# A change to a kernel

A Trainium2 kernel in raw Bass. Each change is traced through the code before it is run; then its result is given, and at the end why.

## The inputs

From the reference program:

~~~python
kernel_name = 'mk_gnn_ffn_d1_gnn_r8_b8a4d5'
~~~

The reference program's inputs, by name, type and shape:

~~~text
x: float32 [1250, 768]
src: int32 [41250]
dst: int32 [41250]
L0_gnn_W1: float32 [768, 768]
L0_gnn_att_src1: float32 [768]
L0_gnn_att_dst1: float32 [768]
L0_gnn_b1: float32 [768]
L0_gnn_W2: float32 [768, 768]
L0_gnn_att_src2: float32 [768]
L0_gnn_att_dst2: float32 [768]
L0_gnn_b2: float32 [768]
L0_ffn_Wqkv: float32 [768, 2304]
L0_ffn_Wproj: float32 [768, 768]
L0_ffn_Wrouter: float32 [768, 8]
L0_ffn_W1: float32 [8, 768, 384]
L0_ffn_W2: float32 [8, 384, 768]
L0_ffn_ln1_g: float32 [768]
L0_ffn_ln1_b: float32 [768]
L0_ffn_ln2_g: float32 [768]
L0_ffn_ln2_b: float32 [768]
~~~

## The kernel

This version passes the check below. Parts that the changes do not touch are left out, as marked.

~~~python
import numpy as np
import concourse.bass as bass
from concourse import mybir
from contextlib import ExitStack
N = 1250
P = 125
T = N // P
D = 768
KD = D // 128
HALF = D // 2
EDGES = 41250
H = 12
# ... lines 13 to 21 left out
NG = N // GQ
# ... lines 23 to 25 left out
BANK = 512
S = 128
TILES = (2 * N + NE * (S - 1)) // S
# ... lines 29 to 43 left out
PACK = -(-N // 3)
# ... lines 45 to 67 left out
        self.eng, self.sem, self.base, self.turn, self.n = eng, sem, 0, 0, 0
    def did(self, ins):
        ins.then_inc(self.sem, 1)
        self.n += 1
# ... lines 72 to 74 left out
        self.base, self.n, self.turn, self.per = self.base + self.n, 0, i * per, per
# ... lines 76 to 78 left out
def build(nc, x, src, dst, gw1, gas1, gad1, gb1, gw2, gas2, gad2, gb2,
# ... lines 80 to 85 left out
    hid_d = nc.dram_tensor("hid_d", (N, D), f32).ap()
    xa_d = nc.dram_tensor("xa_d", (N, D), f32).ap()
    xn_d = nc.dram_tensor("xn_d", (N, D), f32).ap()
    xg_d = nc.dram_tensor("xg_d", (N, ROW), f32).ap()
    base = (nc.sbuf_base + 63) // 64 * 64
    top = [0]
    def put(name, shape, dt, at=None):
# ... lines 93 to 116 left out
    far = put("far", [P, FARS, N], bf16)
    esb = put("esb", [P, N], f32)
    LAT = top[0]
    lg2 = put("lg2", [P, 2, N], f32)
    cand = put("cand", [P, N], bf16)
# ... lines 122 to 124 left out
    assert top[0] <= FREE + 2 * 4 * KD * N + 32
    top[0] = FREE + 2 * (4 * KD * N + 16)
# ... lines 127 to 139 left out
    pthi = put("pthi", [P, 2, N], f32r, at=WAT)
    ptlo = put("ptlo", [P, 2, N], f32r, at=put.end)
    diag1 = put("diag1", [P, N], f32, at=WAT)
# ... lines 143 to 181 left out
    xthi = put("xthi", [128, KD, N], f32r, at=XT)
    xtlo = put("xtlo", [128, KD, N], f32r, at=put.end)
    VAT = put.end
    val = put("val", [P, H // 2, T, 128], f32, at=VAT)
    HEADS = put.end
    outt = put("outt", [128, H // 2, T * 128], f32, at=VAT)
    qst = put("qst", [128, 2, N], f32r, at=HEADS)
    q2 = put("q2", [128, 2, N], f32r, at=put.end)
    kst = put("kst", [128, 2, N], f32r, at=put.end)
    k2 = put("k2", [128, 2, N], f32r, at=put.end)
    raw = put("raw", [128, 2, N], f32, at=put.end)
# ... lines 193 to 200 left out
    zt = put("zt", [128, N], f32, at=put.end)
# ... lines 202 to 235 left out
    both = put("both", [P, T, NE], f32, at=put.end)
# ... lines 237 to 279 left out
    with ctx:
        ps = ctx.enter_context(nc.psum_tensor("ps", [128, 8 * BANK], f32))
        sems = {}
        def sem(name):
            if name not in sems:
                sems[name] = ctx.enter_context(nc.semaphore(name))
            return sems[name]
        def bank(b, rows=128, cols=BANK):
            return ps[0:rows, b * BANK:b * BANK + cols]
        def two(b, rows, cols):
            return ps[0:rows, b * BANK:(b + 2) * BANK].rearrange("p (a c) -> p a c", a=2)[:, :, 0:cols]
# ... lines 291 to 318 left out
        def split_act(act, n, stage, hi, chunks=range(KD)):
            for k in chunks:
                act.wait_ge(sem(f"w_in{k % 2}"), 16 * (KD // 2 * n + k // 2 + 1))
                act.activation(hi[:, k, :], stage[:, k % 2, :], ACT.Copy).then_inc(sem("w_hi"), 1)
# ... lines 323 to 327 left out
        def transposes2(pe, t):
# ... lines 329 to 334 left out
            for k in range(KD):
                at = k // 3 * BANK + k % 3 * P
                last = pe.transpose(ps[:, at:at + P], hin[:, u, k * 128:(k + 1) * 128], ident[0:P, 0:P])
# ... lines 338 to 357 left out
        def higher2(act, t):
            act.wait_ge(sem("tile_raw"), T + t + 3)
            act.wait_ge(sem("tile_y"), T + t + 1)
            act.activation(halves(txhi2[:, t % 2, :]), two(0, 128, 3 * P), ACT.Copy).then_inc(sem("tile_hi"), 1)
        def result2(act, t):
            act.wait_ge(sem("tile_y"), T + t + 3)
            act.wait_ge(sem("agg_sum"), T + 2)
            act.activation(halves(hhi[:, t, :]), two(4 + 2 * (t % 2), P, HALF), ACT.Copy).then_inc(sem("tile_yhi"), 1)
# ... lines 366 to 402 left out
        def broadcast2_pe(pe):
# ... lines 404 to 408 left out
            pe.matmul(bank(3, P, 125), ones[:, 0:P], diag1[:, 1125:N], start=True, stop=True)\
                .then_inc(sem("agg_esb_raw"), 1)
        def broadcast2_act(act):
            act.wait_ge(sem("agg_esb_raw"), 3)
            act.activation(halves(esb[:, 0:1000]), two(0, P, 500), ACT.Copy).then_inc(sem("agg_esb"), 1)
            act.activation(esb[:, 1000:1125], bank(2, P, 125), ACT.Copy).then_inc(sem("agg_esb"), 1)
            act.wait_ge(sem("agg_esb_raw"), 4)
            act.activation(esb[:, 1125:N], bank(3, P, 125), ACT.Copy).then_inc(sem("agg_esb"), 1)
# ... lines 417 to 424 left out
        def v_turn(pe, t):
# ... lines 426 to 430 left out
            for k in range(KD):
                at = (t % 2 * 2 + k // 3) * BANK + k % 3 * P
                last = pe.transpose(ps[:, at:at + P], vtin[:, t % 3, k * 128:(k + 1) * 128], ident[0:P, 0:P])
# ... lines 434 to 449 left out
        def v_higher(act, t):
            act.wait_ge(sem("tile_raw"), 2 * T + t + 3)
            act.activation(xthi[:, :, t * P:(t + 1) * P].rearrange("p (a k) c -> p a k c", a=2),
                           two(t % 2 * 2, 128, 3 * P).rearrange("p a (k c) -> p a k c", k=3), ACT.Copy).then_inc(sem("tile_hi"), 1)
        def v_out(act, t):
            act.wait_ge(sem("tile_y"), 2 * T + t + 3)
            act.activation(val[:, :, t, :].rearrange("p (a r) c -> p a r c", a=2),
                           two(4 + 2 * (t % 2), P, HALF).rearrange("p a (r c) -> p a r c", c=128), ACT.Copy)\
# ... lines 458 to 487 left out
        def turned(pe, n, t, u):
            pe.wait_ge(sem("agg_w"), t + (T * n + 1))
            pe.wait_ge(sem("agg_lo"), t + (T * n + 1))
            for s in range(T):
                at = (s // 4) * BANK + s % 4 * P
                last = pe.transpose(ps[0:P, at:at + P], lg2[:, u, s * P:(s + 1) * P], ident[0:P, 0:P])
# ... lines 494 to 504 left out
        def agg_pe(pe, n):
            def sums(t, u, steps=range(2 * T)):
                for i in steps:
# ... lines 508 to 519 left out
        def nine_act(act):
            act.wait_ge(sem("agg_esb_raw"), 1)
            act.activation(halves(esb[:, 0:1000]), two(4, P, 500), ACT.Copy).then_inc(sem("agg_esb"), 1)
            act.activation(esb[:, 1000:1125], bank(0, P, 125), ACT.Copy).then_inc(sem("agg_esb"), 1)
        def last_act(act):
            act.wait_ge(sem("agg_esb_raw"), 2)
            act.activation(esb[:, 1125:N], bank(1, P, 125), ACT.Copy).then_inc(sem("agg_esb"), 1)
# ... lines 527 to 533 left out
        def higher(act, n, t):
            act.wait_ge(sem("agg_raw"), t + (T * n + 3))
            act.wait_ge(sem("agg_sum"), t + (T * n + 1))
            act.activation(halves(pthi[:, t % 2, 0:1000]), two(0, P, 500), ACT.Copy).then_inc(sem("agg_hi"), 1)
            act.activation(pthi[:, t % 2, 1000:N], bank(2, P, 250), ACT.Copy).then_inc(sem("agg_hi"), 1)
        def distant(act, n, t):
# ... lines 540 to 543 left out
            act.activation(far[:, t % FARS, :], cnt[:, t, 0:N], ACT.Relu, scale=-FAR, bias=viol[0:P, 2:3]).then_inc(sem("far_ready"), 1)
# ... lines 545 to 565 left out
            dve.wait_ge(sem("far_ready"), T * n + t + 1)
            order.did(dve.tensor_tensor_reduce(cand[:, :], esb[:, :], far[:, t % FARS, :], 1.0, -FAR, ALU.subtract, ALU.max,
                                               zsum[:, t % 2, 2:3]))
        def shift_sum(dve, order, n, t):
            order.wait()
            order.did(dve.tensor_scalar(zsum[:, t % 2, 3:4], zsum[:, t % 2, 2:3], ed[:, t:t + 1], -1.0, ALU.add, ALU.mult))
        def shift(dve, order, n, t):
            order.wait()
            dve.scalar_tensor_tensor(zsum[:, t % 2, 0:1], zsum[:, t % 2, 3:4], SLOPE, zsum[:, t % 2, 3:4], ALU.mult, ALU.min)\
                .then_inc(sem("agg_m"), 1)
        def leaky(dve, n, t):
            dve.wait_ge(sem("agg_sl"), t + (T * n + 1))
            dve.scalar_tensor_tensor(lg2[:, t % 2, :], esb[:, :], ed[:, t:t + 1], lg2[:, t % 2, :], ALU.add, ALU.max)\
                .then_inc(sem("agg_l"), 1)
        def weigh(dve, n, t):
            dve.wait_ge(sem("agg_e"), t + (T * n + 1))
            dve.scalar_tensor_tensor(lg2[:, t % 2, :], lg2[:, t % 2, :], 1.0, cnt[:, t, 0:N], ALU.mult, ALU.mult,
                                     accum_out=wsum[:, t:t + 1]).then_inc(sem("agg_w"), 1)
        def lower(dve, n, t):
            dve.wait_ge(sem("agg_hi"), 2 * t + (2 * T * n + 2))
            dve.tensor_tensor(halves(ptlo[:, t % 2, 0:1000]), two(0, P, 500), halves(pthi[:, t % 2, 0:1000]).bitcast(f32), ALU.subtract)
            dve.tensor_tensor(ptlo[:, t % 2, 1000:N], bank(2, P, 250), pthi[:, t % 2, 1000:N].bitcast(f32), ALU.subtract)\
                .then_inc(sem("agg_lo"), 1)
        def ending(dve, order, n, t, finish):
            order.did(dve.reciprocal(zsum[:, t % 2, 5:6], wsum[:, t:t + 1]))
            dve.wait_ge(sem("agg_sum"), t + (T * n + 3))
            order.wait()
            finish(t, t % 2)
        def agg_dve(dve, order, n, before, finish, after):
            def maximum(t):
                far_max(dve, order, n, t)
                shift_sum(dve, order, n, t)
                shift(dve, order, n, t)
            def step(k):
                if k == 0:
                    lower(dve, n, 0)
                if k + 1 < T:
                    weigh(dve, n, k + 1)
                if 0 < k < T:
                    lower(dve, n, k)
                before(k)
                if 0 <= k - 2 < T:
                    ending(dve, order, n, k - 2, finish)
                if k + 2 < T:
                    leaky(dve, n, k + 2)
                after(k)
                if k + 3 < T:
                    maximum(k + 3)
            maximum(0)
            leaky(dve, n, 0)
            maximum(1)
            weigh(dve, n, 0)
            leaky(dve, n, 1)
            maximum(2)
            dve.wait_ge(sem("agg_w"), T * n + 1)
            for k in range(T + 3):
                step(k)
            dve.wait_ge(sem("agg_w"), T * (n + 1))
        PV0 = UNITS + RING
        PAIR = 2 * UNITS
        ROUGH_AT = ((3, 5, 7, 9, 11, 13, 15, 17, 19, 21), (6, 8, 10, 12, 14, 16, 17, 19, 21, 22))
        OUT_AT = ((9, 13, 19, 23), (8, 14, 19, 23))
        MAXIMA_AT = (23, 23)
        SET_M_AT = (23, 23)
# ... lines 630 to 636 stand in the diff
        def by_pool(j):
            return j % 5 in (0, 2, 4)
        def wait_lo(eng, p, e, j):
            n = UNITS * e + j
            pool = by_pool(j)
            each = sum(by_pool(k) == pool for k in range(PAIR))
            count = sum(by_pool(k) == pool for k in range(n + 1)) - sum(by_pool(k) == pool for k in range(n + 1, 0))
            eng.wait_ge(sem("pr_lo_pool" if pool else "pr_lo"), each * p + (count + 3))
        def attention_pe(pe):
            pe.sem_inc(sem("pv"), PV0)
            def project(p, between=None, ahead=None):
                pe.wait_ge(sem("wq_lo"), p + 2)
                if not isinstance(p, int):
                    pe.wait_ge(sem("m_set"), 4 * p)
                for m in range(2):
                    for c, (at, n) in enumerate(CHUNKS):
                        if m:
                            pe.wait_ge(sem("raw_set"), 6 * p + c + 1)
                            if c == 2 and ahead:
                                ahead()
                        for k in range(KD):
                            last = three(pe, bank(c, 128, n), wqhi[:, m, k, :], wqlo[:, m, k, :],
                                         xthi[:, k, at:at + n], xtlo[:, k, at:at + n], k == 0, k == KD - 1)
                        last.then_inc(sem("qk_raw"), 1)
                        if m == c == 0 and between:
# ... lines 662 to 668 stand in the diff
                    if e == 1:
# ... lines 670 to 678 stand in the diff
                for t in range(T):
                    at = (t // 4) * BANK + t % 4 * P
                    last = pe.transpose(ps[0:1, at:at + P], mcol[:, e, t:t + 1], ident[0:P, 0:P])
                last.then_inc(sem("m_raw"), 1)
            def scores(p, e, j):
                g, kp = j // 5, j % 5
                b, ago = place(e, j)
                pe.wait_ge(sem("exp"), PAIR * p + (UNITS * e + j - ago + 1 + 3))
                for z in range(2):
                    kt = 2 * kp + z
                    o = ps[0:P, (3 + b) * BANK + z * GQ:(3 + b) * BANK + (z + 1) * GQ]
                    pe.matmul(o, kst[:, e, kt * P:(kt + 1) * P], qst[:, e, g * GQ:(g + 1) * GQ],
                              start=True, stop=False)
                    last = pe.matmul(o, k2[:, e, kt * P:(kt + 1) * P], q2[:, e, g * GQ:(g + 1) * GQ],
                                     start=False, stop=True)
                last.then_inc(sem("st"), 1)
            def weighted(p, e, j):
                g, kp = j // 5, j % 5
                r = (UNITS * e + j) % RING
                wait_lo(pe, p, e, j)
                if kp == 0:
                    pe.wait_ge(sem("o_row"), 2 * NG * p + (NG * e + g + 1))
                    if not (isinstance(p, int) and p == H // 2 - 1 and NG * e + g >= NG + 2):
                        pe.wait_ge(sem("o_part"), 2 * NG * p + (NG * e + g + 1))
                if j == 0:
                    pe.wait_ge(sem("v_set"), 2 * p + e + 1)
                b = (6 + (NG * e + g) % 2) * BANK
                for z in range(2):
                    kt = 2 * kp + z
                    hi, lo = prhi[:, r, z * GQ:(z + 1) * GQ], prlo[:, r, z * GQ:(z + 1) * GQ]
                    pe.matmul(ps[:, b:b + GQ], vhi[:, e, kt, :], hi, start=kt == 0, stop=False)
                    pe.matmul(ps[0:HD, b:b + GQ], vlo[:, e, kt, :], hi, start=False, stop=False)
                    last = pe.matmul(ps[:, b:b + GQ], vhi[:, e, kt, :], lo, start=False, stop=kt == T - 1)
                last.then_inc(sem("pv"), 1)
            def start(p, e, between=lambda j: None):
                pe.wait_ge(sem("m_set"), 4 * p + (2 * e + 2))
                pe.wait_ge(sem("qk_split"), 2 * p + (e + 1))
                pe.wait_ge(sem("q2_set"), 2 * p + (e + 1))
                for j in range(LAG):
                    scores(p, e, j)
                    between(j)
            def head(p, e, other):
                for j in range(LAG, UNITS):
                    scores(p, e, j)
                    weighted(p, e, j - LAG)
                    if other is not None and j in ROUGH_AT[e]:
                        rough(*other, ROUGH_AT[e].index(j))
                    if other is not None and j == MAXIMA_AT[e]:
                        maxima(*other)
            def tail(p, e, js=range(UNITS - LAG, UNITS)):
                for j in js:
                    weighted(p, e, j)
            def pair(p, last):
                head(p, 0, (p, 1))
                if not last:
                    tail(p, 0, (UNITS - 3, UNITS - 2))
                    project(p + 1, lambda: tail(p, 0, (UNITS - 1,)), lambda: start(p, 1))
                    head(p, 1, (p + 1, 0))
                    start(p + 1, 0, lambda j: weighted(p, 1, UNITS - LAG + j))
                else:
                    start(p, 1, lambda j: weighted(p, 0, UNITS - LAG + j))
                    head(p, 1, None)
                    tail(p, 1)
            for i in range(T - 2):
                v_turn(pe, i + 1)
                v_half(pe, i // 2, i % 2)
            v_turn(pe, T - 1)
            v_half(pe, T // 2 - 1, 0)
            pe.wait_ge(sem("tile_lo"), 3 * T + 2)
            project(0)
            v_half(pe, T // 2 - 1, 1)
            for t in range(T):
                rough(0, 0, t)
                v_half(pe, (T + t) // 2, t % 2)
            maxima(0, 0)
            pe.wait_ge(sem("tile_yfree"), 3 * T + 2)
            start(0, 0)
            with pe.Fori(0, H // 2 - 1) as p:
                pair(p, False)
            pair(H // 2 - 1, True)
        def attention_act(act):
            def split_qk(p):
                act.wait_ge(sem("wq_in"), 32 * p + 32)
                if not isinstance(p, int) or p > 0:
                    act.wait_ge(sem("qk_raw"), 6 * p)
                act.activation(wqhi[:, :, :, :].rearrange("p m k c -> p (m k c)"),
                               wqst[:, :, :, :].rearrange("p m k c -> p (m k c)"), ACT.Copy).then_inc(sem("wq_hi"), 1)
            def set_raw(p, chunks=range(6)):
                if (not isinstance(p, int) or p > 0) and chunks[0] == 0:
                    act.wait_ge(sem("qk_split"), 2 * p)
                for j in chunks:
                    m, c = j // 3, j % 3
                    at, n = CHUNKS[c]
                    act.wait_ge(sem("qk_raw"), 6 * p + (j + 1))
                    act.activation(raw[:, m, at:at + n], bank(c, 128, n), ACT.Copy).then_inc(sem("raw_set"), 1)
            def set_k(p, e):
                r = 64 * e
                act.wait_ge(sem("raw_set"), 6 * p + 6)
                act.wait_ge(sem("q_hi"), 2 * p + e + 1)
# ... lines 778 to 786 stand in the diff
            def numerators(p, e, g):
                act.wait_ge(sem("pv"), PAIR * p + (UNITS * e + 5 * g + 5 + PV0))
                if e == g == 0:
                    act.wait_ge(sem("v_set"), 2 * p + 2)
                b = (6 + (NG * e + g) % 2) * BANK
                act.activation(outt[64 * e:64 * e + HD, ds(p, 1), g * GQ:(g + 1) * GQ].rearrange("c o q -> c (o q)"),
                               ps[0:HD, b:b + GQ], ACT.Copy).then_inc(sem("o_part"), 1)
            def exps(p, e, between):
                for j in range(UNITS):
                    n = UNITS * e + j
                    act.wait_ge(sem("st"), PAIR * p + (n + 1))
                    act.wait_ge(sem("pv"), PAIR * p + (n + 1 + PV0 - RING))
                    act.activation(prhi[:, n % RING, :], bank(3 + n % 3, P, 2 * GQ), ACT.Exp, scale=float(HD) ** -0.5)
                    wait_lo(act, p, e, j - place(e, j)[1])
                    act.activation(prob[:, n % 3, :], bank(3 + n % 3, P, 2 * GQ), ACT.Exp, scale=float(HD) ** -0.5)\
                        .then_inc(sem("exp"), 1)
# ... lines 803 to 814 stand in the diff
                for g, j in enumerate(NUM_AT[0]):
                    steps[j] = lambda g=g: numerators(p, 0, g)
                if not isinstance(p, int) or p > 0:
                    steps[4] = lambda: numerators(p - 1, 1, NG - 1)
                exps(p, 0, steps)
                if not last:
                    for g, j in enumerate(NUM_AT[1]):
                        more[j] = lambda g=g: numerators(p, 1, g)
                    set_raw(p + 1, (0,))
                    numerators(p, 0, NG - 1)
                    set_raw(p + 1, range(1, 5))
                else:
                    more[4] = lambda: numerators(p, 0, NG - 1)
                    for t in range(2):
                        more[O_HI_AT[t]] = lambda t=t: o_hi(act, t)
                exps(p, 1, more)
            act.sem_inc(sem("exp"), 3)
            act.sem_inc(sem("o_part"), 2)
            for t in range(T // 2 - 1):
                if t:
                    v_higher(act, 2 * t + 2)
                v_higher(act, 2 * t + 3)
                v_out(act, t)
                if t == 1:
# ... lines 839 to 846 stand in the diff
            pair(0, False)
            with act.Fori(0, H // 2 - 2) as i:
                pair(i + 1, False)
            pair(H // 2 - 1, True)
        def lower_part(eng, p, e, j, done):
            n = UNITS * e + j
            eng.wait_ge(sem("exp"), PAIR * p + (n + 1 + 3))
            if done == "pr_lo_pool":
                alone(eng)
            eng.tensor_tensor(prlo[:, n % RING, :], prob[:, n % 3, :], prhi[:, n % RING, :].bitcast(f32), ALU.subtract)\
                .then_inc(sem(done), 1)
        def lower_qk(dve, p, m):
            dve.wait_ge(sem("wq_hi"), p + 1)
            last = dve.tensor_tensor(wqlo[:, m, :, :], wqst[:, m, :, :], wqhi[:, m, :, :].bitcast(f32), ALU.subtract)
            if m == 1:
                last.then_inc(sem("wq_lo"), 1)
        def attention_dve(dve, order):
            dve.sem_inc(sem("o_row"), 2)
            dve.sem_inc(sem("pr_lo"), 3)
            dve.wait_ge(sem("set_pool"), HEADS_CLEAR)
            def split(p, e, step):
                r = 64 * e
                if step == 0:
                    dve.wait_ge(sem("raw_set"), 6 * p + 3)
                    if not isinstance(p, int) or p > 0:
                        dve.wait_ge(sem("st"), PAIR * p + (UNITS * e - UNITS))
                    dve.tensor_copy(qst[r:r + 64, e, :], raw[r:r + 64, 0, :]).then_inc(sem("q_hi"), 1)
                elif step == 1:
                    dve.wait_ge(sem("raw_set"), 6 * p + 6)
                    dve.tensor_copy(kst[r:r + 64, e, :], raw[r:r + 64, 1, :]).then_inc(sem("k_hi"), 1)
                elif step == 2:
                    dve.wait_ge(sem("q_hi"), 2 * p + e + 1)
                    dve.tensor_tensor(qst[64 - r:128 - r, e, :], raw[r:r + 64, 0, :], qst[r:r + 64, e, :].bitcast(f32),
# ... lines 880 to 886 stand in the diff
                dve.tensor_reduce(mcol[:, e, t:t + 1], ps[0:P, 0:N], AX.X, ALU.max, negate=True).then_inc(sem("max"), 1)
            def pv_done(p, e, g):
                dve.wait_ge(sem("pv"), PAIR * p + (UNITS * e + 5 * g + 5 + PV0))
                if e == g == 0:
                    dve.wait_ge(sem("v_set"), 2 * p + 2)
                return (6 + (NG * e + g) % 2) * BANK
            def heads(p, e, g):
                return outt[64 * e:64 * e + HD, ds(p, 1), g * GQ:(g + 1) * GQ].rearrange("c o q -> c (o q)")
            def outputs(p, e, g):
                b = pv_done(p, e, g)
                dve.tensor_copy(zt[64 * e:64 * e + HD, g * GQ:(g + 1) * GQ], ps[HD:2 * HD, b:b + GQ]).then_inc(sem("o_row"), 1)
            def last_outputs(p, g):
                b = pv_done(p, 1, g)
                z = zt[HD:2 * HD, g * GQ:(g + 1) * GQ]
                order.did(dve.reciprocal(z, ps[HD:2 * HD, b:b + GQ]))
                order.wait()
                dve.tensor_tensor(heads(p, 1, g), ps[0:HD, b:b + GQ], z, ALU.mult).then_inc(sem("o_row"), 1)
            def inverse(p, g, both):
                dve.wait_ge(sem("o_row"), 2 * NG * p + (g + 3))
                rows = 2 * HD if both else HD
                order.did(dve.reciprocal(zt[0:rows, g * GQ:(g + 1) * GQ], zt[0:rows, g * GQ:(g + 1) * GQ]))
            def quotients(p, g, both):
                order.wait()
                dve.wait_ge(sem("o_part"), 2 * NG * p + (g + 3))
                dve.tensor_tensor(heads(p, 0, g), heads(p, 0, g), zt[0:HD, g * GQ:(g + 1) * GQ], ALU.mult)
                if both:
                    dve.tensor_tensor(heads(p - 1, 1, g), heads(p - 1, 1, g), zt[HD:2 * HD, g * GQ:(g + 1) * GQ], ALU.mult)
            def head(p, e, other, steps, ending):
                for j in range(UNITS):
                    if other is not None and j in ROUGH_AT[e]:
                        maximum(*other, ROUGH_AT[e].index(j))
                    if not by_pool(j):
                        lower_part(dve, p, e, j, "pr_lo")
                    if j in OUT_AT[e]:
                        ending(OUT_AT[e].index(j))
                    if j in steps:
                        steps[j]()
            def turn(p, both):
                head(p, 0, (p, 1), {LOWER_QK_AT[m]: lambda m=m: lower_qk(dve, p + 1, m) for m in range(2)},
                     lambda g: outputs(p, 0, g))
                for g in range(NG):
                    if g == 2:
                        outputs(p, 0, NG - 1)
                    inverse(p, g, both)
                    quotients(p, g, both)
                split(p + 1, 0, 0)
                split(p + 1, 0, 2)
                head(p, 1, (p + 1, 0), {SPLIT_AT: lambda: split(p + 1, 0, 1), SPLIT_AT + 1: lambda: split(p + 1, 0, 3)},
                     lambda g: outputs(p, 1, g))
                for step in (0, 2, 1, 3):
                    split(p + 1, 1, step)
                outputs(p, 1, NG - 1)
            def last_turn(p):
                def apart(at, first):
                    steps = {j: lambda g=g: inverse(p, g + first, True) for g, j in enumerate(at)}
                    steps.update({j + 2: lambda g=g: quotients(p, g + first, True) for g, j in enumerate(at)})
                    return steps
                head(p, 0, (p, 1), apart(LAST_AT[0], 0), lambda g: outputs(p, 0, g))
                outputs(p, 0, NG - 1)
                steps = apart(LAST_AT[1], 3)
                steps.update({j: lambda t=t: o_lo(dve, t) for t, j in enumerate(O_LO_AT)})
                head(p, 1, None, steps, lambda g: last_outputs(p, g))
                last_outputs(p, NG - 1)
            for step in range(4):
# ... lines 951 to 961 left out
        def o_hi(act, t):
# ... lines 963 to 965 left out
            act.activation(oxhi[:, t % 2, :].rearrange("p (k c) -> p k c", k=KD), outt[:, :, t * P:(t + 1) * P], ACT.Copy)\
# ... lines 967 to 973 left out
        def o_pe(pe):
# ... lines 975 to 989 left out
            def turn(t):
# ... lines 991 to 996 left out
                for k in range(KD):
# ... lines 998 to 1001 left out
                    last = pe.transpose(ps[:, at:at + P], xnr[:, t % 2, k * 128:(k + 1) * 128], ident[0:P, 0:P])
# ... lines 1003 to 1037 left out
        def experts_pe(pe):
            def turn(j):
                pe.wait_ge(sem(f"g_in{j % 4}"), 16 * (j // 4 + 1))
                pe.wait_ge(sem("rows_lo"), T + j)
                for k in range(KD):
                    at = k // 3 * BANK + k % 3 * S
                    last = pe.transpose(ps[:, at:at + S], rows(j)[:, k * 128:(k + 1) * 128], ident[:, :])
# ... lines 1045 to 1054 left out
            def turn_h(j):
# ... lines 1056 to 1058 left out
                for f in range(KF):
                    last = pe.transpose(ps[:, 3 * BANK + f * S:3 * BANK + (f + 1) * S], gel[:, f * 128:(f + 1) * 128], ident[:, :])
# ... lines 1061 to 1221 left out
            sp.dma_start(xg_d.rearrange("(t p) c -> p t c", p=P)[:, :, D:ROW], gate[:, :, :]).then_inc(sem("gates_out"), 16)
            sp.wait_ge(sem("logit_raw"), T)
            for e in range(NE):
                if e >= 1:
                    sp.wait_ge(sem("w2_in"), 16 * e)
                if e == 2:
                    sp.wait_ge(sem("route_dve"), LAST_TILES)
                if e >= 2:
                    sp.wait_ge(sem("w2_lo"), sp.value_load(upto[0:1, e - 2:e - 1], min_val=1, max_val=TILES + 1))
                sp.dma_start(w2st[:, e % 2, :, :], w2.rearrange("e (k r) f -> e r k f", r=128)[e, :, :, :]).then_inc(sem("w2_in"), 16)
            for name in ("add_first", "add_second"):
                for r in range(3):
                    sp.wait_ge(sem(f"{name}{r}"), 16 * ((TILES + 2 - r) // 3))
        @block.gpsimd
        def _(pool):
            order = Order(pool, sem("pool_order"))
            pool.memset(eraw[:, :, :, :], -1).then_inc(sem("set_pool"), 1)
            order.did(pool.memset(ident[:, :], 0.0))
            order.did(pool.memset(edge[:, :, 0:LEAD], -1.0))
            order.did(pool.memset(lohi[:, 0, :], 0.0))
            order.did(pool.memset(lohi[:, 1, :], float(N)))
            order.did(pool.memset(lohi[:, 2, :], 0.0))
            order.wait()
            order.did(pool.affine_select(out=ident[:, :], in_=ident[:, :], compare_op=ALU.not_equal, fill=1.0,
                                         base=0, pattern=[[-1, 128]], channel_multiplier=1))
            for j in range(1, T):
                end = STARTS[j] + WINDOW if j < T - 1 else ECOLS
                order.did(pool.memset(lohi[:, 0, STARTS[j - 1] + WINDOW:end], float(P * j)))
            for j in range(T - 1):
                order.did(pool.memset(lohi[:, 1, STARTS[j]:STARTS[j + 1]], float(P * (j + 1))))
            order.wait()
            pool.sem_inc(sem("set_pool"), 1)
            order.did(pool.iota(iota[:, :], [[1, COUNTS_IN_ROW]], base=0, channel_multiplier=0, allow_small_or_imprecise_dtypes=True))
            order.did(pool.iota(selfc[:, :], [[P, T]], base=0, channel_multiplier=1, allow_small_or_imprecise_dtypes=True))
            order.did(pool.memset(ones[:, :], 1.0))
            order.did(pool.tensor_copy(identb[:, :], ident[0:P, 0:P]))
            order.did(pool.memset(selfw[:, :, :], 0.0))
            for m in range(3):
                for r in range(3):
                    order.wait()
                    order.did(pool.affine_select(out=selfw[:, m, :], in_=selfw[:, m, :], compare_op=ALU.not_equal, fill=256.0 ** r,
                                                 base=m - r, pattern=[[-3, 43]], channel_multiplier=1))
            order.wait()
            pool.sem_inc(sem("set_pool"), 1)
            pool.sem_inc(sem("wq_lo"), 1)
            def set_v(p, e, part):
                values = val[:, ds(p, 1), :, HD * e:HD * (e + 1)].rearrange("p o t c -> p (o t) c")
                if part == 0:
                    pool.wait_ge(sem("pv"), PAIR * p + (UNITS * e - UNITS + PV0))
                    alone(pool)
                    pool.tensor_copy(vhi[:, e, :, 0:HD], values).then_inc(sem("v_hi"), 1)
                else:
                    pool.wait_ge(sem("v_hi"), 2 * p + (e + 1))
                    alone(pool)
                    pool.tensor_tensor(vlo[:, e, :, :], values, vhi[:, e, :, 0:HD].bitcast(f32), ALU.subtract)\
                        .then_inc(sem("v_set"), 1)
            def head(p, e, steps):
                for j in range(UNITS):
                    if by_pool(j):
                        lower_part(pool, p, e, j, "pr_lo_pool")
                    if j in steps:
                        steps[j]()
            pool.sem_inc(sem("pr_lo_pool"), 3)
            pool.wait_ge(sem("agg_sum"), 2 * T + 2)
            order.did(pool.memset(q2[:, :, :].bitcast(f32), 0.0))
# ... lines 1287 to 1294 stand in the diff
            order.did(pool.memset(vhi[:, :, :, HD:].bitcast(f32), 1.0))
            order.wait()
            pool.wait_ge(sem("tile_yfree"), 3 * T + 2)
            set_v(0, 0, 0)
            set_v(0, 0, 1)
            with pool.Fori(0, H // 2 - 1) as p:
                head(p, 0, {0: lambda: set_v(p, 1, 0), 5: lambda: set_v(p, 1, 1)})
                head(p, 1, {0: lambda: set_v(p + 1, 0, 0), 5: lambda: set_v(p + 1, 0, 1)})
            steps, more = {0: lambda: set_v(H // 2 - 1, 1, 0), 5: lambda: set_v(H // 2 - 1, 1, 1)}, {}
            for k in range(KD):
                (steps, more)[k // 3][5 * (k % 3) + 10] = lambda k=k: split_pool(pool, 3, wpst, wphi, wplo, (k,))
            head(H // 2 - 1, 0, steps)
            head(H // 2 - 1, 1, more)
            leave(pool, "gpsimd")
            enter(pool, "gpsimd", PH_ATT)
            order.did(pool.iota(iota8[:, :], [[1, NE]], base=0, channel_multiplier=0, allow_small_or_imprecise_dtypes=True))
            order.did(pool.iota(iotap[:, :], [[1, S]], base=0, channel_multiplier=0, allow_small_or_imprecise_dtypes=True))
            order.did(pool.memset(reach[:, :, 0:1], 1.0))
            order.did(pool.iota(iotat[:, :], [[S, TILES]], base=0, channel_multiplier=0, allow_small_or_imprecise_dtypes=True))
            order.did(pool.iota(iotaf[:, :], [[1, TILES]], base=0, channel_multiplier=0, allow_small_or_imprecise_dtypes=True))
            order.did(pool.iota(slotid[:, :], [[S, TILES]], base=0, channel_multiplier=1, allow_small_or_imprecise_dtypes=True))
            order.did(pool.iota(token[:, :], [[P, T]], base=1, channel_multiplier=1, allow_small_or_imprecise_dtypes=True))
            order.did(pool.iota(twice[:, :], [[2 * P, T]], base=1, channel_multiplier=2, allow_small_or_imprecise_dtypes=True))
            order.did(pool.iota(thr[:, :], [[S, T]], base=0, channel_multiplier=0, allow_small_or_imprecise_dtypes=True))
            order.did(pool.memset(zmask[:, :, :], 1.0))
            order.did(pool.memset(ecol[:, 7, :], 1.0))
            order.did(pool.iota(ecol[:, 6, :].rearrange("p (a b) -> p a b", b=2), [[0, NE // 2], [1, 2]], base=0, channel_multiplier=0,
                                allow_small_or_imprecise_dtypes=True))
            order.did(pool.affine_select(out=tri[:, :], in_=ones[:, 0:P], compare_op=ALU.is_gt, fill=0.0,
                                         base=0, pattern=[[1, P]], channel_multiplier=-1))
            order.wait()
            order.did(pool.memset(zmask[:, :, 0:1], 0.0))
            order.wait()
            pool.sem_inc(sem("route_consts"), 1)
            for t in range(T):
                u = t % 2
                pool.wait_ge(sem("o_read"), t + 1)
                pool.dma_start(out[t * P:(t + 1) * P, :], accr[:, u, :], accum_op=ALU.add).then_inc(sem(f"sum_out{u}"), 16)
            def gather(j):
                if j >= 4:
                    pool.wait_ge(sem("rows_raw"), T + j - 3)
                    pool.wait_ge(sem("gslot"), j - 3)
                pool.indirect_dma_start(out=rows(j), out_offset=None, in_=xg_d[:, :],
                                        in_offset=bass.IndirectOffsetOnAxis(ap=index[:, 0, j:j + 1], axis=0))\
                    .then_inc(sem(f"g_in{j % 4}"), 16)
            def add_first(j):
                pool.wait_ge(sem("y_row2"), j + 1)
                pool.indirect_dma_start(out=out[:, :], out_offset=bass.IndirectOffsetOnAxis(ap=index[:, 1, j:j + 1], axis=0),
                                        in_=results(j), in_offset=None, compute_op=ALU.add,
                                        bounds_check=N - 1, oob_is_err=False)\
                    .then_inc(sem(f"add_first{j % 3}"), 16)
            def add_second(j):
                if j >= 1:
                    pool.wait_ge(sem(f"add_first{(j - 1) % 3}"), 16 * ((j - 1) // 3 + 1))
                pool.indirect_dma_start(out=out[:, :], out_offset=bass.IndirectOffsetOnAxis(ap=index[:, 2, j:j + 1], axis=0),
                                        in_=results(j), in_offset=None, compute_op=ALU.add,
                                        bounds_check=N - 1, oob_is_err=False)\
                    .then_inc(sem(f"add_second{j % 3}"), 16)
            pool.wait_ge(sem("marked"), 1)
            order.did(pool.tensor_tensor(marked[:, 1, :], marked[:, 1, :], twice[:, :], ALU.mult))
            order.wait()
            order.did(pool.tensor_tensor(marked[:, 0, :], marked[:, 1, :], token[:, :], ALU.subtract))
            order.wait()
            pool.tensor_scalar(marked[:, 1, :], marked[:, 0, :], -1.0, -1.0, ALU.mult, ALU.add).then_inc(sem("marked"), 1)
            for u in range(2):
# ... lines 1360 to 1374 left out
        def _(pe):
            pe.wait_ge(sem("set_pool"), CONSTS)
            pe.wait_ge(sem("start_dve"), EDGES_F)
            for a in range(2):
                for c in range(3):
                    last = pe.transpose(ps[:, a * BANK + c * 128:a * BANK + (c + 1) * 128], efl[:, a, c, :], ident[:, :])
            last.then_inc(sem("start_pe"), 1)
            pe.wait_ge(sem("start_dve"), VIOL)
            pe.matmul(ps[0:1, 2 * BANK:2 * BANK + 1], viol[:, 0:1], viol[:, 1:2], start=True, stop=True).then_inc(sem("start_pe"), 1)
# ... lines 1384 to 1389 left out
            def transposes1(t):
                pe.wait_ge(sem("h1_row"), t + 1)
                pe.wait_ge(sem("tile_lo"), t + 2)
                for k in range(KD):
                    at = k // 3 * BANK + k % 3 * P
                    last = pe.transpose(ps[:, at:at + P], tin[:, t % 2, k * 128:(k + 1) * 128], ident[0:P, 0:P])
# ... lines 1396 to 1480 left out
        def _(act):
            def stats(t):
# ... lines 1483 to 1485 left out
                act.activation(lnj[:, :], row, ACT.Copy, accum_out=lnc[:, t, 0:1]).then_inc(sem("ln"), 1)
                act.wait_ge(sem("ln"), 4 * t + 1)
                act.activation(lnc[:, t, 1:2], lnc[:, t, 0:1], ACT.Copy, scale=-1.0 / D).then_inc(sem("ln"), 1)
# ... lines 1489 to 1498 left out
            def higher1(t):
                act.wait_ge(sem("tile_raw"), t + 3)
                act.wait_ge(sem("tile_y"), t + 1)
                act.activation(halves(txhi[:, t % 2, :]), two(0, 128, 3 * P), ACT.Copy).then_inc(sem("tile_hi"), 1)
            def result1(t):
                act.wait_ge(sem("tile_y"), t + 3)
                act.activation(halves(hhi[:, t, :]), two(4 + 2 * (t % 2), P, HALF), ACT.Copy).then_inc(sem("tile_yhi"), 1)
            def counted(j):
                act.wait_ge(sem("oh_free"), WINDOW * (j + 1))
                act.activation(packed[:, j % 2, :], bank(count_bank(j), P, PACK), ACT.Copy).then_inc(sem("cnt_read"), 1)
            def unpacked(j):
                act.wait_ge(sem("cnt_read"), j + 1)
                act.activation(cnt[:, j, 0:3 * PACK].rearrange("p (c three) -> p c three", three=3),
                               packed[:, j % 2, :].bitcast(u8).rearrange("p (c four) -> p c four", four=4)[:, :, 0:3], ACT.Copy)\
# ... lines 1513 to 1516 left out
            def weights2(k):
                act.wait_ge(sem(f"w_in{k % 2}"), 16 * (KD // 2 + k // 2 + 1))
                act.wait_ge(sem("oh_free"), STEPS)
                act.activation(whi2[:, k, :], wst[:, k % 2, :], ACT.Copy).then_inc(sem("w_hi"), 1)
# ... lines 1521 to 1535 left out
            for g in range(SCHEDULE):
# ... lines 1537 to 1543 left out
                if g < 2 * KD and g % 2 == 0:
                    act.wait_ge(sem(f"w_in{g // 6}"), 16 * (KD // 2))
                    act.activation(whi[:, g // 2, :], wall[:, g // 2, :], ACT.Copy).then_inc(sem("w_hi"), 1)
# ... lines 1547 to 1598 left out
            def ahead(k):
# ... lines 1600 to 1602 left out
                if 0 <= k - 2 < KD:
                    act.activation(wvhi[:, k - 2, :], wvst[:, k - 2, :], ACT.Copy).then_inc(sem("w_hi"), 1)
# ... lines 1605 to 1613 left out
            def last_hi():
                act.wait_ge(sem("logit_raw"), T - 1)
                act.wait_ge(sem("tile_raw"), 3 * T + 3)
                act.activation(ythi[:, 0:3, :], bank(0, 128, 3 * P).rearrange("p (k c) -> p k c", k=3), ACT.Copy)\
                    .then_inc(sem("tile_hi"), 1)
                act.wait_ge(sem("rows_raw"), T)
                act.activation(ythi[:, 3:KD, :], bank(1, 128, 3 * P).rearrange("p (k c) -> p k c", k=3), ACT.Copy)\
                    .then_inc(sem("rows_hi"), 1)
            def y_hi(t):
# ... lines 1623 to 1625 left out
                act.activation(ythi[:, :, :].rearrange("p (a k) c -> p a (k c)", a=2), two(0, 128, 3 * P), ACT.Copy)\
# ... lines 1627 to 1631 left out
            act.activation(wrhl[:, :, 0:NE], wrst[:, :, :], ACT.Copy).then_inc(sem("route_act"), 1)
# ... lines 1633 to 1641 left out
            def split_w1(j):
# ... lines 1643 to 1645 left out
                act.activation(w1hi[:, j % 2, :, :].rearrange("p k c -> p (k c)"),
                               w1all[:, ds(e, 1), :, :].rearrange("p o k c -> p (o k c)"), ACT.Copy).then_inc(sem("w1_hi"), 1)
            def split_w2(j):
# ... lines 1649 to 1655 left out
                act.activation(w2hi[:, u, :, :].rearrange("p k c -> p (k c)"),
                               w2st[:, ds(s, 1), :, :].rearrange("p o k c -> p (o k c)"), ACT.Copy)\
                    .then_inc(sem("w2_hi"), 1)
            def x_hi(j):
                act.wait_ge(sem("rows_raw"), T + j + 1)
                act.activation(xhi[:, :, :].rearrange("p (a k) c -> p a (k c)", a=2), two(0, 128, 3 * S), ACT.Copy)\
# ... lines 1662 to 1667 left out
            def ht_hi(j):
# ... lines 1669 to 1671 left out
                act.activation(hthi[:, :, :].rearrange("p f c -> p (f c)"), bank(3, 128, KF * S), ACT.Copy).then_inc(sem("ht_hi"), 1)
            def row(j):
# ... lines 1674 to 1679 left out
                act.activation(halves(results(j)), two(4 + 2 * u, S, HALF), ACT.Copy, scale=gslot[:, j:j + 1])\
# ... lines 1681 to 1707 left out
        def _(dve):
# ... lines 1709 to 1741 left out
            dve.tensor_scalar(flag[0:1, 0:1], ps[0:1, 2 * BANK:2 * BANK + 1], 0.0, None, ALU.is_gt).then_inc(sem("start_dve"), 1)
# ... lines 1743 to 1887 left out
            with dve.Else():
                order.n = at_branch
                dve.memset(ps[0:P, 2 * BANK:4 * BANK], 0.0).then_inc(sem("cleared"), 1)
# ... lines 1891 to 2168 left out
def kernel(**inputs):
# ... lines 2170 to 2177 left out
    o = nc.dram_tensor("out_0_dram", (N, D), mybir.dt.float32, kind="ExternalOutput").ap()
# ... lines 2179 to 2181 left out
~~~

## The check

Each version is built for the chip and then run in the instruction-level simulator with its race detector on. The run must end, and the outputs must be finite and agree with the reference within bounds. A version can fail by a data race, a semaphore race, a deadlock, NaN or inf, wrong values, a read of memory that it has not written, or a refusal by the build. The simulator fills memory that was never written with NaN and refuses most reads of bytes that still belong to an earlier tile.

## Change 1, to the kernel above

~~~diff
--- before.py
+++ after.py
@@ -630,7 +630,8 @@
         NUM_AT = ((8, 13, 18, 22), (9, 13, 18, 22))
         O_HI_AT, O_LO_AT = (18, 21), (20, 24)
         LAST_AT = ((10, 14, 20), (1, 5))
-        SPLIT_AT, SET_K_AT, SET_Q_AT, SPLIT_QK_AT, LOWER_QK_AT = 2, (0, 3), 7, 9, (12, 14)
+        SPLIT_AT, SET_K_AT, SET_Q_AT, SPLIT_QK_AT, LOWER_QK_AT = 2, (0, 3), (1, 4), 9, (12, 14)
+        ROUGH_PARTS = ((0, 0, 400), (1, 512, 1024), (0, 1024, N), (1, 400, 512))
         def place(e, j):
             n = UNITS * e + j
             return n % 3, 2 if n < 2 else 3
@@ -662,7 +663,8 @@
                             between()
             def rough(p, e, t):
                 if t == 0:
-                    pe.wait_ge(sem("q_lo"), 2 * p + e + 1)
+                    pe.wait_ge(sem("q_hi"), 2 * p + e + 1)
+                    pe.wait_ge(sem("q2_set"), 2 * p + e + 1)
                     pe.wait_ge(sem("k_hi"), 2 * p + e + 1)
                     pe.wait_ge(sem("kst_set"), 2 * p + e + 1)
                     pe.wait_ge(sem("raw_set"), 6 * p + 6)
@@ -670,9 +672,10 @@
                         pe.wait_ge(sem("m_set"), 4 * p + 2)
                 else:
                     pe.wait_ge(sem("max"), 20 * p + 10 * e + t)
-                for c, (a, b) in enumerate(((0, 512), (512, 1024), (1024, N))):
-                    last = pe.matmul(bank(c, P, b - a), qst[:, e, t * P:(t + 1) * P],
-                                     kst[:, e, a:b], start=True, stop=True)
+                for other, a, b in ROUGH_PARTS:
+                    r = 64 * (1 - e if other else e)
+                    last = pe.matmul(ps[0:P, a:b], (q2 if other else qst)[r:r + 64, e, t * P:(t + 1) * P],
+                                     kst[r:r + 64, e, a:b], start=True, stop=True)
                 last.then_inc(sem("rough"), 1)
             def maxima(p, e):
                 pe.wait_ge(sem("max"), 20 * p + 10 * e + T)
@@ -778,9 +781,10 @@
                 act.activation(kst[64 - r:128 - r, e, :], raw[r:r + 64, 1, :], ACT.Copy).then_inc(sem("kst_set"), 1)
             def set_q(p, e):
                 r = 64 * e
-                act.activation(q2[r:r + 64, e, :], qst[r:r + 64, e, :].bitcast(f32), ACT.Copy).then_inc(sem("q2_set"), 1)
+                act.wait_ge(sem("q_hi"), 2 * p + e + 1)
+                act.activation(q2[64 - r:128 - r, e, :], qst[r:r + 64, e, :].bitcast(f32), ACT.Copy).then_inc(sem("q2_set"), 1)
             def set_m(p, e):
-                r = 64 * (1 - e)
+                r = 64 * e
                 act.wait_ge(sem("m_raw"), 2 * p + e + 1)
                 act.activation(halves(q2[r:r + 1, e, 0:1000]), two(0, 1, 500), ACT.Copy).then_inc(sem("m_set"), 1)
                 act.activation(q2[r:r + 1, e, 1000:N], bank(2, 1, 250), ACT.Copy).then_inc(sem("m_set"), 1)
@@ -803,12 +807,12 @@
                     if j in between:
                         between[j]()
             def pair(p, last):
-                steps = {SET_K_AT[0]: lambda: set_k(p, 1), SET_Q_AT: lambda: set_q(p, 1), SET_M_AT[0]: lambda: set_m(p, 1)}
+                steps = {SET_K_AT[0]: lambda: set_k(p, 1), SET_Q_AT[0]: lambda: set_q(p, 1), SET_M_AT[0]: lambda: set_m(p, 1)}
                 more = {}
                 if not last:
                     steps[SPLIT_QK_AT] = lambda: split_qk(p + 1)
                     more = {LAG - 1: lambda: set_raw(p + 1, (5,)), SET_K_AT[1]: lambda: set_k(p + 1, 0),
-                            SET_Q_AT: lambda: set_q(p + 1, 0), SET_M_AT[1]: lambda: set_m(p + 1, 0)}
+                            SET_Q_AT[1]: lambda: set_q(p + 1, 0), SET_M_AT[1]: lambda: set_m(p + 1, 0)}
                 else:
                     for k in range(KD):
                         (steps, more)[k // 3][5 * (k % 3) + 9] = lambda k=k: split_act(act, 3, wpst, wphi, (k,))
@@ -839,8 +843,8 @@
                     split_qk(0)
             set_raw(0)
             set_k(0, 0)
+            set_q(0, 0)
             v_out(act, T // 2 - 1)
-            set_q(0, 0)
             for t in range(T // 2, T):
                 v_out(act, t)
             set_m(0, 0)
@@ -880,7 +884,7 @@
                                       ALU.subtract).then_inc(sem("q_lo"), 1)
                 else:
                     dve.wait_ge(sem("k_hi"), 2 * p + e + 1)
-                    dve.tensor_tensor(k2[r:r + 64, e, :], raw[r:r + 64, 1, :], kst[r:r + 64, e, :].bitcast(f32),
+                    dve.tensor_tensor(k2[64 - r:128 - r, e, :], raw[r:r + 64, 1, :], kst[r:r + 64, e, :].bitcast(f32),
                                       ALU.subtract).then_inc(sem("qk_split"), 1)
             def maximum(p, e, t):
                 dve.wait_ge(sem("rough"), 20 * p + (10 * e + t + 1))
@@ -1287,8 +1291,8 @@
             pool.wait_ge(sem("v_row"), T)
             order.did(pool.memset(k2[:, :, :].bitcast(f32), 0.0))
             order.wait()
-            order.did(pool.memset(k2[64:65, 0, :].bitcast(f32), 1.0))
-            order.did(pool.memset(k2[0:1, 1, :].bitcast(f32), 1.0))
+            order.did(pool.memset(k2[0:1, 0, :].bitcast(f32), 1.0))
+            order.did(pool.memset(k2[64:65, 1, :].bitcast(f32), 1.0))
             order.wait()
             pool.sem_inc(sem("set_pool"), 1)
             pool.wait_ge(sem("tile_y"), 3 * T + 2)
~~~

### Trace

1. Hunks in order.
 (a) `SET_Q_AT` becomes `(1, 4)`, and `ROUGH_PARTS` is new with four column ranges.
 (b) `rough` waits on `q_hi` and `q2_set` in place of `q_lo`.
 (c) Its three 128-row matmuls become four 64-row ones over `qst`, `q2` and `kst`, into PSUM columns 0 to 1250 (banks 0 to 2).
 (d) `set_q` gains a wait on `q_hi` and writes `q2[64 - r:128 - r]`. `set_m` writes row `64 * e`.
 (e) `steps` and `more` use the indexed `SET_Q_AT`.
 (f) `set_q(0, 0)` moves ahead of `v_out(act, T // 2 - 1)`.
 (g) `split` step 3 writes `k2[64 - r:128 - r]`.
 (h) The rows of ones in `k2` move to row 0 for e=0 and row 64 for e=1.

2. Does the score product still add up? For e=0, `qst` holds q_hi in rows 0-63 and q_lo in rows 64-127. `kst` holds k_hi in rows 0-63 and its rounded copy in rows 64-127. After the change `q2[64:128, 0]` holds q_hi, `k2[64:128, 0]` holds k_lo, `q2[0:1, 0]` holds m and `k2[0:1, 0]` holds 1. Rows 1-63 of both are zero from the memsets. The sum is hi·hi + lo·hi + hi·lo + m, as before. For e=1, q_hi and k_lo lie in rows 0-63, and m and 1 in row 64, with zeros in 65-127. All four layout edits agree, and no k_lo write covers the row of ones.

3. Does `rough` still bound the scores? Part `(0, 0, 400)` with e=0 gives r=0, so `qst[0:64]` meets `kst[0:64]`, hi by hi. Part `(1, 512, 1024)` gives r=64, so `q2[64:128]` (q_hi) meets `kst[64:128]` (the copy of k_hi). For e=1 the rows swap to 64 and 0. The q_lo term is dropped, which moves the maximum by a rounding residue. The shift m enters every exponent of a query alike and cancels in `outt` over `zt`. Values hold.

4. Coverage and legality of the parts. 0-400, 400-512, 512-1024 and 1024-1250 tile 0-1250 with no gap, and `maximum` reads `ps[0:P, 0:N]`. Each part stays in one bank: 0, 1, 2, 0. Both operands of each matmul start at the same partition, 0 or 64, with 64 rows, which the Trainium skill's tensor engine page allows as a row tile position. `q2`, `qst` and `kst` are all f32r.

5. Bank 0 is now written from two row tiles: part 1 (row group r) and part 4 (the other). The skill's PSUM page warns that different row tiles must not reach one bank at the same time. Can they overlap? Issue is part 1 (400 columns, group r), part 2 (512, other), part 3 (226, group r), part 4 (112, other). The tensor engine page has matmuls start and end in program order. Part 4 needs the other row group, held by part 2 for 512 columns, while part 1 streams only 400. Part 4 therefore begins at least about 112 columns after part 1 stopped streaming, with a like drain for both. The next `rough` waits on `max` for t, which follows the DVE read, so part 4 of one trip cannot meet part 1 of the next. The columns are also disjoint. The order rests on the queue rather than on a semaphore, so a strict detector could object; nothing printed shows that it does.

6. Part 4 has `start=True` in bank 0 after part 1 wrote there. That clears written-bits for the whole bank but leaves data. Part 1 has `stop=True` and nothing accumulates on it later, so the DVE reads intact values.

7. Who now orders the q_lo rows for `scores`? The `q_lo` wait is gone. `start` waits `qk_split` at 2p+e+1, incremented by split step 3. Steps run 0,2,1,3 or 0,1,2,3 on DVE, so step 2 always precedes step 3. The vector engine is a strict FIFO and an op does not start until the pipe empties, so step 3's completion carries step 2's write. `rough` itself no longer reads the q_lo rows. Ordered.

8. `q2` writes against reads. `set_q(p, e)` overwrites rows that `scores(p-1, e)` read. Its new wait `q_hi` ≥ 2p+e+1 follows split step 0, which waits `st` ≥ 50p+25e-25, exactly the count after head e of pair p-1. For p=0 the `q_hi` wait follows DVE's `set_pool` wait at `HEADS_CLEAR`; the constant is left out, but DVE's writes of `k2` hung on that same wait before. The read of `qst` by `set_q` precedes `scores` through `q2_set`, and the next step 0 waits for those scores. `set_m` writes row 64e while `rough` reads rows from 64(1-e): disjoint.

9. `k2` in step 3: inputs `raw[r]` and `kst[r]` start in one quadrant, so the two-input hang condition is not met, and only the output moves by 64 partitions, as step 2's output does. Its old readers finished before step 0 of the same split.

10. Is there a cycle through the new `q2_set` wait? First p, e=1: PE reaches `rough(p, 1, 0)` at j=3, having issued scores 0-3 and weighted 0. ACT does `set_k(p, 1)` after exp 0 and `set_q(p, 1)` after exp 1, which needs `st` 2 and older `pv` and `lo` counts. `q_hi` 2p+2 is a wait `set_k` already made. DVE blocks in `maximum` at j=3 only after lower_part 1. No cycle.

 For (p+1, 0), PE is at j=6, after scores 6 and weighted 3. ACT reaches `set_q` after exp 4, whose `wait_lo` asks for unit 1 of head 1, done by DVE at j=1. DVE meets `maximum` at j=6, after split 1 at j=2 and split 3 at j=3. Split 1 needs `raw_set` from `more[LAG - 1]`; the tail units show LAG to be 3, hence key 2. No cycle.

 Prologue: `set_q(0, 0)` follows `set_k(0, 0)`, which had already waited for `q_hi` 1, so the move adds no block.

11. Dictionary keys. `steps` holds 0, 1, 4, 9, 23 and (8, 13, 18, 22). `more` holds 2, 3, 4, 23 and (9, 13, 18, 22). In the last pair `more[4]` is `numerators`, and `set_q` is absent there. Nothing is overwritten. `q2_set` is incremented once per (p, e), in order (0,0), (0,1), (1,0), matching 2p+e+1.

12. PSUM guards for banks 0-2 (`raw_set` 6p+6, `m_set` 4p+2 for e=1, `max`) remain. `set_m` reads partition 0 and writes partition 0 or 64, both legal starts.

13. Weighing: the layout swap is consistent, the counts match and no cycle appears. The riskiest access is part 4's write into bank 0 from the other row group, closed by in-order matmuls, part 2's 512 columns in that row group, and the `max` wait before the next trip. What remains is a possible objection to that bank sharing. The forecast is a pass.

Verdict before the run: it passes the check (chance of passing: 83 in 100).

### Result

The version failed with a data race.

~~~text
PsumBankConflict: PSUM bank conflict (core 0): PE WRITE(ps) and the earlier PE WRITE(ps) both use PSUM bank 0, partitions 0-31, and nothing orders them: the earlier instruction is PE instruction #2994 and engine PE is only synchronized with PE instructions through #2975. PSUM collision: two Tensor Engine matmuls from different row tiles (stationary operands at SBUF partitions 0 and 64, tiling mode 64x128) write the same PSUM bank quadrant (partitions 0-124 and 0-124) without ordering. The PE array runs different row tiles of one tiling mode concurrently; on trn2 this is NRT error 1004 (PSUM_COLLISION) at 4 or more fp32 columns per matmul and silently wrong sums at 1-2 columns.
Prior Instruction I-8122 :  PE Matmult wait:S[raw_set]>=6 out=[dt.float32@ps_set:[[4096, 125], [1, 400]]] in=[dt.float32r@kst_119_set:[[2500, 64], [1, 400]], dt.float32r@qst_117_set:[[2500, 64], [1, 125]]] start_tensor_calc=True stop_tensor_calc=True tile_size=(64, 128) tile_position=(0, 0) 
Current Instruction I-8125 :  PE Matmult out=[dt.float32@ps_set+400:[[4096, 125], [1, 112]]] in=[dt.float32r@kst_119_set+160400:[[2500, 64], [1, 112]], dt.float32r@q2_118_set+160000:[[2500, 64], [1, 125]]] start_tensor_calc=True stop_tensor_calc=True tile_size=(64, 128) tile_position=(64, 0)  update:S[rough]++1
~~~

## Trying a fix

Step 5 named this overlap, then trusted queue order. I-8122 is part `(0, 0, 400)` at tile position (0, 0); I-8125 is `(1, 400, 512)` at (64, 0). Both write bank 0, and no wait separates them. One row tile per bank inside each trip removes the need for one.

~~~diff
--- before.py
+++ after.py
@@ -632,5 +632,5 @@
         LAST_AT = ((10, 14, 20), (1, 5))
         SPLIT_AT, SET_K_AT, SET_Q_AT, SPLIT_QK_AT, LOWER_QK_AT = 2, (0, 3), (1, 4), 9, (12, 14)
-        ROUGH_PARTS = ((0, 0, 400), (1, 512, 1024), (0, 1024, N), (1, 400, 512))
+        ROUGH_PARTS = ((0, 0, 512), (1, 512, 1024), (0, 1024, N))
         def place(e, j):
             n = UNITS * e + j
~~~

Three parts still cover columns 0 to 1250, one per bank, so in a trip banks 0 and 2 see one row tile and bank 1 the other. The swap of row tiles between heads lies behind the `max` and `m_set` waits. `rough` still counts once per trip, and the `q2` and `k2` layout stays. The main risk is another fault that the first hid, such as the dropped `q_lo` wait, which DVE order before `qk_split` should cover. Chance of passing: 88 in 100.

The patched version passed the check.

The pass confirms that `((0, 0, 512), (1, 512, 1024), (0, 1024, N))` ends the conflict, and shows no further fault from the dropped `q_lo` wait; the patched version was not run on a chip. It cures the fault without a new wait. It gives up the even share: 626 and 624 columns per row tile become 738 and 512. The 64-row matmuls and the new `q2` and `k2` layout stay. No other printed place shows the slip.

## Why change 1 failed

The deciding rule is on the Trainium skill's PSUM page: two row tiles of one tiling mode may not write one bank quadrant at the same time, and software must order them. Disjoint columns do not help. Before the change these matmuls used all 128 rows, one row tile, so queue order sufficed. Whether the two writes really overlap on a chip behind part 2's 512 columns is not run.

The trace in hindsight. Step 5 went wrong. It found the exact pair and the PSUM page's warning, then closed it with "Part 4 therefore begins at least about 112 columns after part 1 stopped streaming". That is a timing estimate: 512 minus 400, assuming both row groups start together and drain alike. In-order start and end does not mean that one matmul is finished before the next begins; the tensor engine page shows matmuls on different row groups starting about 4 ns apart. The loop over `ROUGH_PARTS` has no wait inside, and its entries, with 512 columns to a bank, showed the conflict before the run. Step 13 repeated the estimate and called the rest "a possible objection".

Step 7 also leaned on the pipe emptying to carry step 2's write. The vector page says the DRAIN is not a data-visibility fence, so that reason claims too much, though the patched version, which keeps the same order, passed.

To carry over. When a full-height matmul is split into row tiles at different start partitions, list the PSUM bank each tile writes. Two row tiles of one tiling mode in one bank quadrant need a wait or an explicit drain between them; column counts and queue order are no substitute.
